# A change to a kernel

A Trainium2 kernel in raw Bass. Each change is traced through the code before it is run; then its result is given, and at the end why.

## The inputs

From the reference program:

~~~python
kernel_name = 'mk_seq_postln_d1_jaxref_r8_4d3ddc'
~~~

The reference program's inputs, by name, type and shape:

~~~text
L0_attn_x: float32 [16, 512, 128]
L0_attn_Wq: float32 [128, 128]
L0_attn_Wk: float32 [128, 128]
L0_attn_Wv: float32 [128, 128]
L0_attn_Wo: float32 [128, 128]
L0_attn_bo: float32 [128]
L0_ffn_gamma: float32 [128]
L0_ffn_beta: float32 [128]
L0_ffn_Wg: float32 [8, 128]
L0_ffn_W1: float32 [8, 128, 512]
L0_ffn_b1: float32 [8, 512]
L0_ffn_W2: float32 [8, 512, 128]
L0_ffn_b2: float32 [8, 128]
~~~

## The kernel

This version passes the check below. Parts that the changes do not touch are left out, as marked.

~~~python
from contextlib import ExitStack
import concourse.bass as bass
from concourse import mybir
F32 = mybir.dt.float32
F32R = mybir.dt.float32r
BF16 = mybir.dt.bfloat16
I32 = mybir.dt.int32
ALU = mybir.AluOpType
ACT = mybir.ActivationFunctionType
AX = mybir.AxisListType
P = 128
HD = 8
# ... lines 13 to 16 left out
class At:
    def __init__(self, value, parity, loop):
        self.value, self.parity, self.loop = value, parity % 2, loop
    def plus(self, k):
        return At(self.value + k, self.parity + k, self.loop)
    def exists(self, n):
        return self.loop or 0 <= self.value < n
# ... lines 24 to 27 left out
def need(eng, sem, per, b, n, passed=None):
    if b.loop or b.value * per + n > 0:
        if passed is None:
            eng.wait_ge(sem, b.value * per + n)
        else:
            wait_apart(eng, passed, sem, b.value * per + n)
def build_program(nc, x, wq, wk, wv, wo, bo, gamma, beta, wg, w1, b1, w2, b2, out):
    NB, S, D = x.shape
    E, _, F = w1.shape
    NH = D // HD
    QB = S // P
    FC = F // P
    T = NB * S
    TOPK = 2
    FIRST = (0, NB - 4, NB)
    SEG = [(FIRST[k + 1] - FIRST[k]) * S for k in range(2)]
# ... lines 44 to 48 left out
    PAIRS = 3 * NH - 5
    SCALE = float(HD) ** -0.5
    GH = 4
    UNITS = 3 * NH // 2
# ... lines 53 to 59 stand in the diff
    rows_d = nc.dram_tensor("rows_d", (BASE[1] + E * REG[1] + E * P, ROW), F32, kind="Internal").ap()
    y_d = nc.dram_tensor("y_d", (T * TOPK, D), F32, kind="Internal").ap()
# ... lines 62 to 68 stand in the diff
            return ctx.enter_context(nc.sbuf_tensor(name, shape, dt))
        def pb(name, shape):
            return ctx.enter_context(nc.psum_tensor(name, shape, F32))
        sems = {}
        def sem(name):
            if name not in sems:
                sems[name] = ctx.enter_context(nc.semaphore(name))
            return sems[name]
        kside = sb("kside", [P, 2, 2, NH // GH, S], F32R)
        qarea = sb("qarea", [P, 12, S], F32R)
        qside = [qarea[:, 4:8], qarea[:, 0:4]]
        qhl, khl = qarea[:, 8:10], qarea[:, 10:12]
        probs = sb("probs", [P, 4, 6 * S])
        vpad = sb("vpad", [P, 2, QB, NH, 32])
# ... lines 83 to 93 stand in the diff
        xc = sb("xc", [P, QB, D])
        xn = sb("xn", [P, 2, QB, TOPK, ROW])
        xnt = sb("xnt", [P, S])
        negmax = sb("negmax", [P, 2, QB, GH])
        mhl = sb("mhl", [P, QB, 2, 2, 2], F32R)
        mt = sb("mt", [2 * GH, S])
        wq_s, wk_s, wv_s, wo_s = (sb(n, [P, D]) for n in ("wq_s", "wk_s", "wv_s", "wo_s"))
        wgt = sb("wgt", [P, E])
        bo_b, gam_b, bet_b = (sb(n, [P, D]) for n in ("bo_b", "gam_b", "bet_b"))
# ... lines 103 to 137 left out
        ys = values_of[1][:, 0:RING * D].rearrange("p (r d) -> p r d", r=RING)
        xst = values_of[1][:, RING * D:RING * D + 4 * P].rearrange("p (r n) -> p r n", r=4)
# ... lines 140 to 145 left out
        y_t = flat[:, 0:8 * S].rearrange("p (r n) -> p r n", r=4)
        x2_t = flat[:, 8 * S:12 * S].rearrange("p (r n) -> p r n", r=4)
        z_t, o_t = (flat[:, 4 * S * k:4 * S * (k + 1)].rearrange("p (r q d) -> p r q d", r=4, q=QB) for k in (3, 4))
# ... lines 149 to 154 left out
        ps_v = pb("ps_v", [P, 512])
        ps_m = pb("ps_m", [P, 512])
        QSTART = [0, P, 2 * P, 3 * P]
        def of_unit(m, u):
            if u < 2:
                return probs[:, m % 4, 0:4 * S].rearrange("p (s n) -> p s n", s=2)[:, :, u * S:u * S + S - u * P]
            return probs[:, m % 4, 4 * S:6 * S].rearrange("p (s n) -> p s n", s=2)[:, :, 0:3 * P]
        def of_block(h, kb):
            c = (h % 2 * 2 + kb) * S if kb < 2 else (4 + h % 2) * S + (kb - 2) * 2 * P
            return probs[:, h // 2 % 4, c:c + S - kb * P]
# ... lines 165 to 174 stand in the diff
                return ps_m[:, 0:(QB + 1) * E]
            return ring[:, 0, 0, 3 * P:3 * P + (QB + 1) * E]
        IN_TURN = [MISC[h] for h in sorted(MISC)]
        HALF = P // 2
        RSTEP, SPARE, MSTEP = 8, 6, 16
        PLACED = (16 * 6, 16 * 6)
        def ready(stage):
            return sem("ready_" + stage)
        def freed(stage):
            return sem("freed_" + stage)
# ... lines 185 to 188 left out
        def turn_bank(n):
            return ps_m if n > ONE_BANK and n % 2 else ps_v
        def segment(n):
            return 0 if n < TILE0[1] else 1
        def expert_steps(i, h):
            if i.loop or i.value < NB or (i.value == NB and h < 5):
                return ()
            n = 2 * ((i.value - NB) * NH + h - 5)
# ... lines 197 to 199 left out
        def last_stage(n, part):
            b, rest = divmod(n - LAST0 - part, LAST_STEP)
# ... lines 202 to 206 left out
        def along(t, n):
            return t.unsqueeze(len(t.shape)).broadcast_to([*t.shape, n])
        def place_max(act, b, g):
            if not b.exists(NB):
                return
            need(act, freed("mT"), 4, b, g + 1, sem("act_passed"))
            act.dma_start(qside[b.parity][SPARE:P:MSTEP, g, :].bitcast(F32), mt[:, :]).then_inc(
                sem("max_placed"), 16)
        def load_heads(queue, t, w, done):
            for k in range(2):
                for p2 in range(2):
                    n = (8 * k + 4 * p2) * HD
                    of = w[:, 64 * k:64 * k + 64].rearrange("r (j p d) -> r p j d", j=GH, p=2)[:, p2]
                    queue.dma_start(t[:, n:n + GH * HD].rearrange("r (j d) -> r j d", j=GH), of).then_inc(
                        sem(done), 16)
        def store_side(sp, b, side, what, hl):
            name = "qk"[what]
            if hl == 0:
                need(sp, sem(name + "_high"), 1, b, 1, sem("sp_passed"))
                need(sp, sem(name + "_placed"), PLACED[what], b, -PLACED[what], sem("sp_passed"))
            else:
                need(sp, freed(name + "T"), 1, b, 1, sem("sp_passed"))
            sp.dma_start(qk_d[b.parity, what, hl], side[:, hl, :].bitcast(F32)).then_inc(
                sem(f"{name}_stored{hl}"), 16)
        def place_side(sp, b, what, hl):
            name = "qk"[what]
            need(sp, sem(f"{name}_stored{hl}"), 16, b, 16, sem("sp_passed"))
            for part in range(3):
                if ((0, 0, 1), (0, 1, 0))[what][part] != hl:
                    continue
                of = qk_d[b.parity, what, hl].rearrange("(g e y) n -> e y g n", e=2, y=2 * HD)
                for e in range(2):
                    row = 2 * part + e
                    to = kside[row:P:RSTEP, b.parity, e] if what else qside[b.parity][row:P:RSTEP]
                    sp.dma_start(to.bitcast(F32), of[e]).then_inc(sem(name + "_placed"), 16)
        def body_sp(sp, i):
            nxt, prev, ahead = i.plus(1), i.plus(-1), i.plus(2)
            if ahead.exists(NB):
                need(sp, sem("xbo_ready"), 1, i, 1, sem("sp_passed"))
                need(sp, ready("xT"), 1, i, 1, sem("sp_passed"))
                sp.dma_start(xin[:, ahead.parity], x_rows[bass.ds(ahead.value * S, S), :].rearrange(
                    "(i p) d -> p i d", p=P)).then_inc(sem(f"x_in{ahead.parity}"), 16)
            if nxt.exists(NB):
                if not i.loop and i.value < 1:
                    sp.wait_ge(sem("kside_set"), nxt.parity + 1)
                    sp.wait_ge(sem("qside_zero"), nxt.parity + 1)
                need(sp, sem("scores_ready"), UNITS, i, 0, sem("sp_passed"))
                if i.exists(NB):
                    need(sp, sem("max_scores"), AUNITS, i, 1, sem("sp_passed"))
                first = not i.loop and i.value < 0
                if i.loop or i.value > 0:
                    sp.dma_start(qside[nxt.parity][SPARE:P:MSTEP, :, :].bitcast(F32),
                                 kside[SPARE + 1:P:MSTEP, nxt.parity, 0].bitcast(F32)).then_inc(sem("q_cleared"), 16)
                store_side(sp, nxt, khl, 1, 0)
                store_side(sp, nxt, khl, 1, 1)
                place_side(sp, nxt, 1, 0)
                if not first:
                    store_side(sp, nxt, qhl, 0, 0)
                    store_side(sp, nxt, qhl, 0, 1)
                place_side(sp, nxt, 1, 1)
                if not first:
# ... lines 268 to 303 stand in the diff
            sp.dma_start(wgt[:, :], wg.rearrange("e d -> d e"),
                         allow_slow_non_contiguous=True).then_inc(sem("weights_in"), 16)
            sp.dma_start(b1_r[:, :], b1.rearrange("e (c p) -> (e c) p", p=P)).then_inc(sem("weights_in"), 16)
# ... lines 307 to 313 left out
            def load_experts(part):
                if part == 0:
# ... lines 316 to 320 left out
                    sp.wait_ge(ready("xT"), NB)
                    sp.dma_start(b2_b, b2.unsqueeze(0).broadcast_to([P, E, D])).then_inc(sem("experts_in"), 16)
# ... lines 323 to 349 left out
            def body(i):
                if not i.loop and i.value == NB - 1:
                    load_experts(0)
                body_sp(sp, i)
                if not i.loop and i.value == NB - 1:
                    load_experts(1)
                    pad_ends(0)
                    for m in range(AHEAD):
# ... lines 358 to 368 stand in the diff
                        for n in expert_steps(i, h):
                            load_tile(n + AHEAD)
            iterations(sp, body, first=0)
            def load_last(b):
# ... lines 373 to 379 left out
                sp.dma_start(y_t[:, b % 4], y_d[b * S * TOPK:(b + 1) * S * TOPK, :].rearrange(
                    "(p i) d -> p (i d)", p=P)).then_inc(sem(f"y_in{b % 4}"), 16)
                sp.dma_start(x2_t[:, b % 4], x2_d[b]).then_inc(sem(f"y_in{b % 4}"), 16)
            def store_last(b):
                sp.wait_ge(sem("o_ready"), b + 1)
                sp.dma_start(out_rows[b * S:(b + 1) * S, :].rearrange("(i p) d -> p i d", p=P),
# ... lines 386 to 403 left out
        def _(pool):
# ... lines 405 to 452 left out
            def body(i):
                nxt, prev, rb, late = i.plus(1), i.plus(-1), i.plus(-2), i.plus(-3)
                for h in range(NH):
# ... lines 456 to 463 left out
                    if late.exists(NB) and 6 <= h <= 13:
# ... lines 465 to 469 left out
                        pool.indirect_dma_start(
                            rows_d, bass.IndirectOffsetOnAxis(ap=slot[:, late.parity, k, q:q + 1], axis=0),
                            xn[:, late.parity, q, k, :], None).then_inc(sem("rows_sent"), 16)
                    if nxt.exists(NB) and h == 15:
                        need(pool, freed("wo"), 1, prev, 1, sem("pool_passed"))
                        need(pool, sem(f"x_in{nxt.parity}"), 8, nxt, 16 - 8 * nxt.parity, sem("pool_passed"))
                        if not i.loop and i.value < 0:
                            pool.wait_ge(sem("weights_in"), 16 * WEIGHTS)
                        pool.tensor_tensor(xbo[:, nxt.parity], xin[:, nxt.parity], across(bo_b[:], QB),
                                           ALU.add).then_inc(sem("xbo_ready"), 1)
                    if prev.exists(NB) and h == 14:
                        need(pool, sem("x1_ready"), 1, prev, 0, sem("pool_passed"))
                        rstd(pool, prev, 0)
                    if rb.exists(NB):
# ... lines 484 to 486 left out
                        if h == 4:
                            need(pool, sem("x2_stored"), 16, rb, 0, sem("pool_passed"))
                            pool.tensor_scalar(x2[:], x1[:], 2.0, None, ALU.mult).then_inc(sem("x2_ready"), 1)
                    for n in expert_steps(i, h):
                        send(n - 1)
            def send(n):
# ... lines 493 to 495 left out
                pool.indirect_dma_start(
                    y_d, bass.IndirectOffsetOnAxis(ap=xs[:, n % RING, D:D + 1].bitcast(I32), axis=0),
                    ys[:, n % RING, :], None, bounds_check=T * TOPK - 1,
                    oob_is_err=False).then_inc(sem(f"sent{n % RING}"), 16)
            def rstd(pool, b, which):
                need(pool, sem(f"var{which}"), 1, b, 1, sem("pool_passed"))
                v, r, s, t, n, m = (rs[:, which, k, :] for k in range(6))
                pool.tensor_scalar(n, mv[:, which, :, 0], -1.0, None, ALU.mult)
                for k, step in enumerate((
                        lambda: pool.tensor_scalar(v, mv[:, which, :, 1], EPS, None, ALU.add),
                        lambda: pool.tensor_tensor(r, v, halfneg[:], ALU.pow),
                        lambda: pool.tensor_tensor(s, r, r, ALU.mult),
                        lambda: pool.tensor_tensor(s, s, v, ALU.mult),
                        lambda: pool.tensor_scalar(s, s, -0.5, 1.5, ALU.mult, ALU.add),
                        lambda: pool.tensor_tensor(t, r, s, ALU.mult),
                        lambda: pool.tensor_tensor(m, n, t, ALU.mult))):
# ... lines 512 to 514 left out
            def make_rows(pool, b, part):
                if part == 0:
                    need(pool, sem("xc_ready"), 1, b, 1, sem("pool_passed"))
                    pool.tensor_tensor(xc[:], xc[:], across(gam_b[:], QB), ALU.mult).then_inc(sem("xn_steps"), 1)
                if part == 1:
                    need(pool, ready("nT"), 1, b.plus(-1), 0, sem("pool_passed"))
                    pool.tensor_copy(xn[:, b.parity, :, :, D].bitcast(I32), dest[:]).then_inc(sem("xn_steps"), 1)
                    need(pool, sem("xn_steps"), 4, b, 2, sem("pool_passed"))
                    pool.tensor_tensor(xn[:, b.parity, :, 0, 0:D], xc[:], across(bet_b[:], QB),
                                       ALU.add).then_inc(sem("xn_steps"), 1)
                    pool.tensor_scalar(dest[:], dest[:], float(TOPK * S), None, ALU.add).then_inc(sem("xn_steps"), 1)
                if part == 2:
                    need(pool, sem("xn_steps"), 4, b, 4, sem("pool_passed"))
                    pool.tensor_copy(xn[:, b.parity, :, 1, 0:D], xn[:, b.parity, :, 0, 0:D]).then_inc(
                        sem("xn_ready"), 1)
            iterations(pool, body)
            def zrstd(b):
# ... lines 532 to 536 left out
                pool.tensor_scalar(n, zmv[:, r, :, 0], -1.0, None, ALU.mult)
                for k, step in enumerate((
                        lambda: pool.tensor_scalar(v, zmv[:, r, :, 1], EPS, None, ALU.add),
                        lambda: pool.tensor_tensor(s, v, halfneg[:], ALU.pow),
                        lambda: pool.tensor_tensor(u, s, s, ALU.mult),
                        lambda: pool.tensor_tensor(u, u, v, ALU.mult),
                        lambda: pool.tensor_scalar(u, u, -0.5, 1.5, ALU.mult, ALU.add),
                        lambda: pool.tensor_tensor(t, s, u, ALU.mult),
                        lambda: pool.tensor_tensor(m, n, t, ALU.mult))):
# ... lines 546 to 548 left out
            for n in STEPS:
                send(n - 1)
                b = last_stage(n, 4)
                if b is not None:
                    zrstd(b)
        @block.scalar
        def _(act):
            load_heads(act, wq_s, wq, "wq_in")
            def body(i):
                nxt, prev, rb = i.plus(1), i.plus(-1), i.plus(-2)
                for h in range(NH):
                    if h == 4 and prev.exists(NB):
                        copy_u(act, prev, 1)
                    if h == 12 and i.exists(NB):
                        copy_u(act, i, 0)
                    for u in range(3):
                        if i.exists(NB):
                            if h % 4 == 0 and u == 0:
                                need(act, sem("pv_done"), 4, i, h // 4 - 1)
                            part = {(0, 0): 0, (0, 2): 1, (1, 1): 2}.get((h % 2, u))
                            if part is not None:
                                need(act, sem("scores_ready"), UNITS, i, 3 * (h // 2) + part + 1)
# ... lines 571 to 576 stand in the diff
                            normalize(rb, 0, 2 * h + u // 2, x1, ysum, "x1_ready")
                        if u != 1 and h in (5, 6) and rb.exists(NB):
                            if h == 5 and u == 0:
                                need(act, sem("xn_ready"), 1, rb, 0)
                            normalize(rb, 1, 2 * (h - 5) + u // 2, xc, x1, "xc_ready")
                        if u == 1:
                            middle(act, h, i, nxt, prev, rb)
                            if h % 4 == 2:
                                place_max(act, *((i, 1), (i, 2), (i, 3), (nxt, 0))[h // 4])
# ... lines 586 to 594 left out
            def copy_v(act, b):
                need(act, ready("v"), 1, b, 1)
                need(act, sem("pv_done"), 4, b.plus(-1), 0)
                if not b.loop and b.value == 0:
                    act.wait_ge(sem("vpad_set"), 1)
                of = ps_m[:].rearrange("p (a g j d) -> p a g j d", a=2 * QB, g=2, j=GH)
                to = vpad[:, b.parity].rearrange("p b (k g j) c -> p (b k) g j c", k=2, g=2)
                nc.scalar.activation(to[:, :, 0, :, 0:HD], of[:, :, 0], ACT.Copy)
                nc.scalar.activation(to[:, :, 1, :, 16:16 + HD], of[:, :, 1], ACT.Copy).then_inc(freed("v"), 1)
            def normalize(b, which, q, dst, src, done):
                if q == 0:
                    need(act, sem(f"rstd{which}"), 7, b, 7)
                ins = nc.scalar.activation(dst[:, q, :], src[:, q, :], ACT.Identity,
                                           bias=rs[:, which, 5, q:q + 1], scale=rs[:, which, 3, q:q + 1])
                if q == QB - 1:
# ... lines 610 to 625 stand in the diff
                        need(act, sem("q_stored1"), 16, nxt, 0)
                        nc.scalar.activation(qhl[:, 0], ps_m[:], ACT.Copy).then_inc(sem("q_high"), 1)
                        if not i.loop and i.value == -1:
                            place_first_q(act, nxt)
                    if h == 2:
                        need(act, ready("kT"), 1, nxt, 1)
                        need(act, sem("k_stored0"), 16, nxt, 0)
                        need(act, sem("k_stored1"), 16, nxt, 0)
                        nc.scalar.activation(khl[:, 0], ps_m[:], ACT.Copy).then_inc(sem("k_high"), 1)
                if rb.exists(NB):
                    if h == 10:
                        need(act, ready("nT"), 1, rb, 1)
                        need(act, ready("lg"), 1, rb, 0)
                        nc.scalar.activation(xnt[:], ps_m[:], ACT.Copy).then_inc(freed("nT"), 1)
                    if h == 15:
                        need(act, sem("route"), ROUTE, rb, 2)
                        nc.scalar.activation(rt[:, 2], rt[:, 1], ACT.Exp).then_inc(sem("gate_exp"), 1)
# ... lines 643 to 655 stand in the diff
                if n == 0:
                    act.wait_ge(sem("b1_ready"), 1)
                    act.wait_ge(sem("pv_done"), 4 * NB)
# ... lines 659 to 670 left out
            def last_norm(b, part):
                r = b % 4
                if part == 0:
# ... lines 674 to 676 left out
                for q in (2 * part, 2 * part + 1):
                    ins = nc.scalar.activation(o_t[:, r, q, :], z_t[:, r, q, :], ACT.Identity,
                                               bias=zrs[:, r, 5, q:q + 1], scale=zrs[:, r, 3, q:q + 1])
                if part == 1:
                    ins.then_inc(sem("o_ready"), 1)
            for n in STEPS:
                hidden(n)
                for part in range(2):
                    b = last_stage(n, 7 + part)
                    if b is not None:
                        last_norm(b, part)
        @block.tensor
        def _(pe):
            turn = {}
            def misc(i, name, off, place):
                b = i.plus(off)
                if not b.exists(NB):
                    return
                at = IN_TURN.index((name, off, place))
                for back in range(1, len(IN_TURN)):
                    n2, off2, place2 = IN_TURN[(at - back) % len(IN_TURN)]
                    b2_ = i.plus(off2 - (1 if at - back < 0 else 0))
# ... lines 699 to 705 stand in the diff
                for q in range(QB):
                    ins = pe.transpose(ps_m[:, q * P:(q + 1) * P], src(q), ident[:])
                return ins
            def st_xT(b, place):
                need(pe, sem(f"x_in{b.parity}"), 8, b, 16 - 8 * b.parity)
                return tr(lambda q: xin[:, b.parity, q, :])
            def st_kT(b, place):
                need(pe, freed("xT"), 1, b, 1)
                if not b.loop and b.value == 0:
                    pe.wait_ge(sem("wk_in"), 16 * 4)
                return pe.matmul(ps_m[:], wk_s[:], xt[:], start=True, stop=True)
            def st_qT(b, place):
                if not b.loop and b.value == 0:
                    pe.wait_ge(sem("wq_in"), 16 * 4)
                return pe.matmul(ps_m[:], wq_s[:], xt[:], start=True, stop=True)
            def st_v(b, place):
                if not b.loop and b.value == 0:
                    pe.wait_ge(sem("wv_in"), 16 * 4)
                for q in range(QB):
                    ins = pe.matmul(ps_m[:, q * P:(q + 1) * P], xt[:, q * P:(q + 1) * P], wv_s[:],
                                    start=True, stop=True)
                return ins
            def st_mT(b, g):
                need(pe, sem("max_split"), 8, b, 2 * g + 2)
                for q in range(QB):
# ... lines 731 to 744 stand in the diff
                    ins = pe.matmul(ps_m[:, q * P:(q + 1) * P], rows16[:, q * P:(q + 1) * P], wo_s[:],
                                    start=True, stop=True)
                return ins
            def st_nT(b, place):
                need(pe, sem("xn_steps"), 4, b, 4)
                return tr(lambda q: xn[:, b.parity, q, 0, 0:D])
            def spare(i, mb, h):
                b = i.plus(-2 if h == LG_STEP else -3)
# ... lines 753 to 756 left out
                    need(pe, sem("exp_done"), UNITS, i if i.exists(NB) else At(NB - 1, NB - 1, False),
                         3 * h // 2 + 1 if i.exists(NB) else UNITS)
                if not i.loop and i.value >= NB:
# ... lines 760 to 766 stand in the diff
                    need(pe, freed("nT"), 1, b, 1)
                    need(pe, sem("route"), ROUTE, b.plus(-1), 14)
                    in_spare = spare_of(b, 2)
# ... lines 770 to 772 left out
                    ins.then_inc(ready("lg"), 1)
# ... lines 774 to 776 left out
                pe.matmul(in_spare, lowerb[:], onehot[:].rearrange("p a e -> p (a e)"), start=True,
                          stop=False)
                for s in range(QB):
# ... lines 780 to 787 stand in the diff
                if not i.exists(NB):
                    return
                g, e, n = m // 2, m % 2, 3 * m + u
                if e == 0 and u == 0:
                    need(pe, sem("max_placed"), 16 * 4, i, 16 * (g + 1))
                mb = i if n < 14 else i.plus(1)
                if mb.exists(NB):
                    need(pe, sem("max_taken"), AUNITS, mb, (n + 11) if n < 14 else n - 13)
                else:
                    need(pe, sem("exp_done"), UNITS, i, n - 2)
                    if n == 3 * LG_STEP // 2 + 3:
                        need(pe, freed("lg"), 1, i.plus(-2), 1)
                for kb, q0, c0 in (((0, 0, 0),), ((1, P, P),), ((2, 2 * P, P), (3, 3 * P, 3 * P)))[u]:
                    for half in range(2):
                        rows = half_of(half)
                        ins = pe.matmul(ring[:, 2 * n % 3, half, c0:c0 + S - q0],
                                        kside[rows, i.parity, e, g, kb * P:(kb + 1) * P],
                                        qside[i.parity][rows, g, q0:S], start=True, stop=True)
                ins.then_inc(sem("scores_ready"), 1)
            def maxima(b, n, i, h):
# ... lines 808 to 811 left out
                if n == 0:
                    if not b.loop and b.value == 0:
# ... lines 814 to 818 left out
                sb_ = i if r else i.plus(-1)
# ... lines 820 to 825 left out
                blocks = (((3, S, 0),), ((2, 3 * P, 0),), ((0, 2 * P, 0), (1, 2 * P, 2 * P)))[n % 3]
                e, g = n // 3 % 2, n // 6
                for qb, nk, c0 in blocks:
                    for half in range(2):
                        rows = half_of(half)
                        pe.matmul(ring[:, (2 * n + 1) % 3, half, c0:c0 + nk],
                                  qside[b.parity][rows, g, qb * P:(qb + 1) * P],
                                  kside[rows, b.parity, e, g, 0:nk], start=(c0 == 0), stop=False)
                for c in range(2):
                    at = HALF * (1 - c)
                    for half in range(2):
                        rows = half_of(half)
                        to = ring[:, (2 * n + 1) % 3, half, :]
                        past = pastb[rows, at:at + P]
# ... lines 840 to 845 left out
                        ins = pe.matmul(to, diagb[rows, at:at + P], past, start=False, stop=(c == 1))
                ins.then_inc(sem("max_scores"), 1)
            def values(b, g, kbs):
                if not b.exists(NB):
                    return
                if kbs[0] == 0:
                    need(pe, sem("masked"), NH, b, GH * (g + 1))
                    if g == 0:
                        need(pe, freed("v"), 1, b, 1)
                    if g % 2 == 0:
                        need(pe, sem("u_copied"), 2, b, g // 2)
                for kb in kbs:
                    for j in range(GH):
                        h = GH * g + j
                        ins = pe.matmul(ps_v[32 * j:32 * j + 32, kb * P:S], vpad[:, b.parity, kb, h, :],
# ... lines 861 to 886 left out
            def first_tiles():
                pe.wait_ge(sem("weights_in"), 16 * WEIGHTS)
                pe.wait_ge(sem("max_taken"), AUNITS * NB)
                pe.wait_ge(sem("exp_done"), UNITS * NB)
                pe.wait_ge(sem("u_copied"), 2 * NB)
# ... lines 892 to 896 left out
            def turn_tile(n):
# ... lines 898 to 902 left out
                pe.transpose(turn_bank(n)[:, 0:P], xs[:, n % RING, 0:D], ident[:]).then_inc(
# ... lines 904 to 913 left out
            def second_product(n):
# ... lines 915 to 922 left out
                for c in range(FC):
                    ins = pe.matmul(ps_s[:, n % 2, 0:D], ht[:, n % 4, c, :],
# ... lines 925 to 938 left out
        def _(dve):
            dve.wait_ge(sem("ident_ready"), 1)
            def fill_kside(par):
                for e in range(2):
                    ins = nc.vector.tensor_copy(kside[:, par, e].rearrange("p g n -> p (g n)"),
                                                spare_ones[:, e:e + 1].broadcast_to([P, NH // GH * S]))
                ins.then_inc(sem("kside_set"), 1)
            of = ident[:, :].rearrange("p (h e l s) -> p s e h l", h=2, e=2, l=2)[:, SPARE]
            for e in range(2):
                nc.vector.tensor_reduce(spare_ones[:, e:e + 1], of[:, e], AX.XY, ALU.add).then_inc(
# ... lines 949 to 951 left out
            def maximum(b, n, part):
# ... lines 953 to 955 left out
                qb, nk, c0 = (((3, S, 0),), ((2, 3 * P, 0),), ((1, 2 * P, 2 * P), (0, P, 0)))[n % 3][part]
# ... lines 957 to 960 left out
                if n % 3 < 2 or part == 1:
# ... lines 962 to 964 left out
            def split_max(b, g, low):
                if not b.exists(NB):
                    return
                if not low:
                    need(dve, sem("max_taken"), AUNITS, b, 6 * (g + 1))
                    need(dve, ready("mT"), 4, b, g)
# ... lines 971 to 975 left out
            def copy_max(b, g):
                if not b.exists(NB):
                    return
                need(dve, ready("mT"), 4, b, g + 1)
                need(dve, sem("max_placed"), 64, b, 16 * g)
                nc.vector.tensor_copy(mt[:], ps_m[0:2 * GH, :]).then_inc(freed("mT"), 1)
            def low_part(b, side, name, high, stage):
# ... lines 983 to 998 stand in the diff
                ins.then_inc(sem("stats"), 1)
            def aggregate(b, which):
                need(dve, sem("stats"), 2, b, which + 1, sem("dve_passed"))
# ... lines 1002 to 1006 left out
            eq1, diff, ex, w1c, m1, rest, eq2, w2c, m2, place, p1, p2 = (rt[:, k] for k in range(12))
            def g(b, k):
                return gates[:, bass.ds(b.value * QB, QB), k]
            ROUTING = [
                lambda b: [V.tensor_reduce(best, lg[:], AX.X, ALU.max)],
                lambda b: [V.tensor_tensor(eq1, lg[:], along(best, E), ALU.is_equal),
                           V.tensor_tensor(diff, lg[:], along(best, E), ALU.subtract)],
                lambda b: [V.tensor_tensor(w1c, eq1, wtab[:], ALU.mult)],
                lambda b: [V.tensor_reduce(c1, w1c, AX.X, ALU.max)],
                lambda b: [V.tensor_tensor(m1, wtab[:], along(c1, E), ALU.is_equal)],
                lambda b: [V.scalar_tensor_tensor(out=rest, in0=m1, scalar=NEG, in1=lg[:], op0=ALU.mult,
                                                  op1=ALU.add)],
                lambda b: [V.tensor_reduce(v2, rest, AX.X, ALU.max)],
                lambda b: [V.tensor_tensor(eq2, rest, along(v2, E), ALU.is_equal),
                           V.tensor_tensor(d_best, v2, best, ALU.subtract)],
                lambda b: [V.tensor_tensor(w2c, eq2, wtab[:], ALU.mult)],
                lambda b: [V.tensor_reduce(c2, w2c, AX.X, ALU.max)],
                lambda b: [V.tensor_tensor(m2, wtab[:], along(c2, E), ALU.is_equal)],
                lambda b: [V.tensor_tensor(onehot[:, 0:QB, :], m1, m2, ALU.add)],
                lambda b: [V.tensor_tensor(place, spare_of(b, 3)[:, 0:QB * E].rearrange("p (q e) -> p q e", e=E),
                                           across(used[:], QB), ALU.add)],
                lambda b: [V.tensor_tensor(used[:], spare_of(b, 3)[:, QB * E:], used[:], ALU.add)],
                lambda b: [V.tensor_tensor(p1, m1, place, ALU.mult), V.tensor_tensor(p2, m2, place, ALU.mult)],
                lambda b: [V.tensor_reduce(z, ex, AX.X, ALU.add)],
                lambda b: [V.scalar_tensor_tensor(out=z, in0=z, scalar=1e-9, in1=e2, op0=ALU.mult, op1=ALU.add)],
                lambda b: [V.tensor_scalar(z, z, 1.0, None, ALU.add)],
                lambda b: [V.reciprocal(g(b, 0), z)],
                lambda b: [V.tensor_tensor(g(b, 1), e2, g(b, 0), ALU.mult)],
            ]
            assert len(ROUTING) == ROUTE
            def route(b, n):
# ... lines 1038 to 1040 left out
                if n == 0:
                    need(dve, freed("lg"), 1, b, 1)
                    if not b.loop and b.value == 0:
# ... lines 1044 to 1046 left out
                if n == 11:
                    need(dve, ready("rk"), 1, b, 0)
# ... lines 1049 to 1052 left out
                if n == 12:
                    need(dve, ready("rk"), 1, b, 1)
                ROUTING[n](b)[-1].then_inc(sem("route"), 1)
            def rows_of(b):
# ... lines 1057 to 1059 left out
                with nc.allow_low_precision(reason="row numbers, whole and under 2**24"):
                    V.tensor_reduce(slot[:, b.parity, 0], p1, AX.X, ALU.add)
                    V.tensor_reduce(slot[:, b.parity, 1], p2, AX.X, ALU.add).then_inc(sem("slot_ready"), 1)
            def body(i):
                nxt, prev, rb, late = i.plus(1), i.plus(-1), i.plus(-2), i.plus(-3)
                for h in range(NH):
                    mb, mg = (i, h // 4 + 2) if h < 8 else (i.plus(1), h // 4 - 2)
                    mu = 6 * mg + 3 * (h % 4 // 2)
                    gb, gg = ((i, 1), (i, 2), (i, 3), (nxt, 0))[h // 4]
                    for half in range(2):
                        at = 2 * h + half
                        if at in (2 * LG_STEP + 1, 2 * RK_STEP + 1) and mb.exists(NB):
                            need(dve, sem("max_scores"), AUNITS, mb, mu + 2)
                        if at == 2 * LG_STEP + 1 and rb.exists(NB):
                            need(dve, ready("lg"), 1, rb, 1)
                            V.tensor_copy(lg[:], spare_of(rb, 2)[:, 0:QB * E].rearrange(
                                "p (q e) -> p q e", e=E)).then_inc(freed("lg"), 1)
                        if at == 2 * RK_STEP + 1:
                            if not i.loop and late.value == FIRST[1]:
# ... lines 1079 to 1091 left out
                        if at >= 26:
                            route(rb, at - 26)
                        if at < 6:
                            route(late, 6 + at)
                        if at == 10:
                            route(late, 14)
                        if at == 11:
                            rows_of(late)
                        if 12 <= at < 17:
                            route(late, 3 + at)
                        if not i.loop and i.value == -1 and at == 8:
                            fill_kside(1)
                        if nxt.exists(NB):
                            if at == 7:
                                low_part(nxt, qhl, "q", "q_high", "qT")
# ... lines 1107 to 1115 stand in the diff
                                V.tensor_tensor(ysum[:], ps_m[:].rearrange("p (q d) -> p q d", q=QB),
                                                xbo[:, prev.parity], ALU.add).then_inc(freed("wo"), 1)
                            if at == 26:
                                need(dve, freed("wo"), 1, prev, 1)
                                statistics(prev, 0, ysum)
                            if at == 27:
                                aggregate(prev, 0)
                        if rb.exists(NB):
                            if at == 4:
                                need(dve, sem("x1_ready"), 1, rb, 1)
# ... lines 1126 to 1134 stand in the diff
                            if at == 12:
                                last_segment()
                            plan_part(1, at - 12)
                        for n in expert_steps(i, h)[half:half + 1]:
# ... lines 1139 to 1155 left out
            def plan_part(k, part):
# ... lines 1157 to 1160 left out
                if part == 0:
# ... lines 1162 to 1167 left out
                    V.tensor_scalar(coef, whole, -float(P), float(REG[k]), ALU.mult, ALU.add)
                    link(V.tensor_tensor_scan(ends, ones8, whole, 0.0, ALU.mult, ALU.add))
                    V.memset(expert, 0.0)
                    link(V.tensor_scalar(row, number, float(P), float(BASE[k]), ALU.mult, ALU.add))
                elif part <= E:
                    e = part - 1
                    V.tensor_scalar(past, number, ends[:, e:e + 1], coef[:, e:e + 1], ALU.is_ge, ALU.mult)
# ... lines 1175 to 1274 left out
~~~

## The check

Each version is built for the chip and then run in the instruction-level simulator with its race detector on. The run must end, and the outputs must be finite and agree with the reference within bounds. A version can fail by a data race, a semaphore race, a deadlock, NaN or inf, wrong values, a read of memory that it has not written, or a refusal by the build. The simulator fills memory that was never written with NaN and refuses most reads of bytes that still belong to an earlier tile. The race detector takes semaphore waits and drains, with what follows from them, as order. Queue order serves between TensorE's matmuls and transposes, except in the row-tile case below; on another engine it does not order a compute instruction's write after an earlier compute instruction's read, whatever the distance. It also counts as data races, when nothing orders them, two engines on one PSUM bank and 32-partition quadrant, reads included; two matmuls from different row tiles of one tiling mode into one bank and quadrant; and two Pool instructions in which different Q7 cores both read or both write the same 16 partitions, the cores being counted from each operand's start partition. A wait on an engine's compute instruction covers its earlier compute instructions. Most reads of SBUF or PSUM bytes last written under another tensor's name are refused, padding included.

## Change 1, to the kernel above

~~~diff
--- before.py
+++ after.py
@@ -53,7 +53,7 @@
     AUNITS = 3 * NH // 2
     ROUTE = 20
     RING = 12
-    WEIGHTS = 6
+    WEIGHTS = 5 + 8
     assert (S, D, NH, QB, FC, E) == (512, 128, 16, 4, 4, 8) and NB % 2 == 0
     x_rows = x.rearrange("b s d -> (b s) d")
     out_rows = out.rearrange("b s d -> (b s) d")
@@ -62,7 +62,7 @@
     qk_d = nc.dram_tensor("qk_d", (2, 2, 2, P, S), F32, kind="Internal").ap()
     w1_d = nc.dram_tensor("w1_d", (E, P, F), F32, kind="Internal").ap()
     w2_d = nc.dram_tensor("w2_d", (E, F, D), F32, kind="Internal").ap()
-    att_d = nc.dram_tensor("att_d", (16, HD, NH, S // 16), F32, kind="Internal").ap()
+    att_d = nc.dram_tensor("att_d", (2, 2, 2 * HD, 16, NH // 2, S // 16), F32, kind="Internal").ap()
     x2_d = nc.dram_tensor("x2_d", (NB, P, QB * D), F32, kind="Internal").ap()
     with ExitStack() as ctx:
         def sb(name, shape, dt=F32):
@@ -83,11 +83,9 @@
         xin = sb("xin", [P, 2, QB, D])
         xbo = sb("xbo", [P, 2, QB, D])
         xt = sb("xt", [P, S])
-        ucp = sb("ucp", [P, S])
-        urec = sb("urec", [P, QB, 8])
-        att = sb("att", [P, QB, D])
-        attt = sb("attt", [P, S])
+        ucp = sb("ucp", [P, 2, S])
         rows16 = sb("rows16", [P, S])
+        sums16 = sb("sums16", [P, S])
         ysum = sb("ysum", [P, QB, D])
         x1 = sb("x1", [P, QB, D])
         x2 = sb("x2", [P, QB, D])
@@ -165,10 +163,10 @@
         def diagonals(m, k):
             step = (S, 2 * P)[k]
             return probs[:, m % 4, 4 * S * k:4 * S * k + 4 * step].rearrange("p (a n) -> p a n", a=4)[:, :, 0:P]
-        PER = {"xT": 1, "qT": 1, "kT": 1, "v": 1, "mT": 4, "uT": 2, "aT": 1, "wo": 1, "nT": 1}
+        PER = {"xT": 1, "qT": 1, "kT": 1, "v": 1, "mT": 4, "wo": 1, "nT": 1}
         MISC = {0: ("xT", 1, 0), 1: ("mT", 0, 1), 2: ("kT", 1, 0), 3: ("qT", 1, 0), 4: ("v", 1, 0),
-                5: ("mT", 0, 2), 6: ("uT", -1, 1), 7: ("aT", -1, 0), 9: ("mT", 0, 3), 10: ("nT", -2, 0),
-                12: ("wo", -1, 0), 13: ("mT", 1, 0), 14: ("uT", 0, 0)}
+                5: ("mT", 0, 2), 9: ("mT", 0, 3), 10: ("nT", -2, 0),
+                12: ("wo", -1, 0), 13: ("mT", 1, 0)}
         LG_STEP, RK_STEP = 12, 4
         def spare_of(b, back):
             if not b.loop and b.value + back >= NB:
@@ -268,36 +266,44 @@
                     place_side(sp, nxt, 0, 0)
                     place_side(sp, nxt, 0, 1)
             if i.loop or i.value < NB:
+                store_attention(sp, prev, 1)
+                load_attention(sp, prev)
                 store_x2(sp, prev.plus(-1))
-                store_attention(sp, prev)
-                load_attention(sp, prev)
+                store_attention(sp, i, 0)
         def store_x2(sp, b):
             if not b.exists(NB):
                 return
             need(sp, sem("x2_ready"), 1, b, 1, sem("sp_passed"))
             sp.dma_start(x2_d[bass.ds(b.value, 1)].rearrange("a p n -> (a p) n"),
                          x2[:, :, :].rearrange("p q d -> p (q d)")).then_inc(sem("x2_stored"), 16)
-        def store_attention(sp, b):
+        def store_attention(sp, b, k):
             if not b.exists(NB):
                 return
-            need(sp, freed("aT"), 1, b, 1, sem("sp_passed"))
-            need(sp, sem("rows16_in"), 16, b, 0, sem("sp_passed"))
-            for d in range(HD):
-                sp.dma_start(att_d[:, d].rearrange("r h o -> h r o"),
-                             attt[d:P:HD, :].rearrange("h (r o) -> h r o", r=16)).then_inc(sem("att_stored"), 16)
+            need(sp, sem("u_copied"), 2, b, k + 1, sem("sp_passed"))
+            if k == 0:
+                need(sp, sem("rows16_in"), 64, b, -64, sem("sp_passed"))
+            for j in range(GH):
+                sp.dma_start(att_d[b.parity, :, :, :, GH * k + j].rearrange("a c r o -> (a c) r o"),
+                             ucp[32 * j:32 * j + 32, k].rearrange("p (r o) -> p r o", r=16)).then_inc(
+                    sem("att_stored"), 16)
         def load_attention(sp, b):
             if not b.exists(NB):
                 return
-            need(sp, sem("att_stored"), 16 * HD, b, 16 * HD, sem("sp_passed"))
+            need(sp, sem("att_stored"), 16 * 2 * GH, b, 16 * 2 * GH, sem("sp_passed"))
             need(sp, ready("wo"), 1, b, 0, sem("sp_passed"))
-            sp.dma_start(rows16[:, :], att_d.rearrange("r d h o -> (r d) (h o)")).then_inc(sem("rows16_in"), 16)
+            for what, t in ((0, rows16), (1, sums16)):
+                for a in range(2):
+                    sp.dma_start(t[:, :].rearrange("p (k a m) -> p a k m", k=2, a=2)[:, a],
+                                 att_d[b.parity, a, HD * what:HD * what + HD].rearrange(
+                                     "c r (k j) o -> (c r) k (j o)", k=2)).then_inc(sem("rows16_in"), 16)
         block = ctx.enter_context(nc.Block())
         @block.sync
         def _(sp):
             sp.dma_start(xin[:, 0], x_rows[0:S, :].rearrange("(i p) d -> p i d", p=P)).then_inc(sem("x_in0"), 16)
             load_heads(sp, wk_s, wk, "wk_in")
             load_heads(sp, wv_s, wv, "wv_in")
-            sp.dma_start(wo_s[:], wo).then_inc(sem("weights_in"), 16)
+            for d in range(HD):
+                sp.dma_start(wo_s[16 * d:16 * d + 16, :], wo[d:D:HD, :]).then_inc(sem("weights_in"), 16)
             body_sp(sp, At(-1, 1, False))
             for t, w in ((bo_b, bo), (gam_b, gamma), (bet_b, beta)):
                 sp.dma_start(t[:], w.unsqueeze(0).broadcast_to([P, D])).then_inc(sem("weights_in"), 16)
@@ -358,11 +364,11 @@
                         load_tile(m)
                 if not i.loop and i.value >= NB:
                     for h in range(NH):
+                        if h == 6:
+                            store_x2(sp, i.plus(-2))
                         if h == 5:
-                            store_x2(sp, i.plus(-2))
-                        if h == 8:
-                            store_attention(sp, i.plus(-1))
-                        if h == 11:
+                            store_attention(sp, i.plus(-1), 1)
+                        if h == 7:
                             load_attention(sp, i.plus(-1))
                         if h == 9 and i.value == NB + 2:
                             pad_ends(1)
@@ -571,6 +577,8 @@
                                 nc.scalar.activation(of_unit(h // 2, part),
                                                      ring[:, 2 * part % 3, :, (0, P, P)[part]:S],
                                                      ACT.Exp, scale=SCALE).then_inc(sem("exp_done"), 1)
+                        if h == 5 and u == 0 and nxt.exists(NB):
+                            copy_v(act, nxt)
                         if u != 1 and h in (0, 1) and rb.exists(NB):
                             if h == 0 and u == 0:
                                 need(act, sem("x2_ready"), 1, rb, 0)
@@ -610,16 +618,16 @@
                     ins.then_inc(sem(done), 1)
             def copy_u(act, b, k):
                 need(act, sem("pv_done"), 4, b, 2 * k + 2)
-                need(act, ready("uT"), 2, b, k)
-                nc.scalar.activation(ucp[:], ps_v[:], ACT.Copy).then_inc(sem("u_copied"), 1)
+                need(act, sem("att_stored"), 16 * 2 * GH, b, 16 * GH * (k - 1))
+                nc.scalar.activation(ucp[:, k].rearrange("p (r o) -> p o r", r=16),
+                                     ps_v[:].rearrange("p (o r) -> p o r", r=16), ACT.Copy).then_inc(
+                    sem("u_copied"), 1)
             def middle(act, h, i, nxt, prev, rb):
                 if nxt.exists(NB):
                     if h == 0:
                         need(act, ready("xT"), 1, nxt, 1)
                         need(act, ready("v"), 1, nxt, 0)
                         nc.scalar.activation(xt[:], ps_m[:], ACT.Copy).then_inc(freed("xT"), 1)
-                    if h == 4:
-                        copy_v(act, nxt)
                     if h == 3:
                         need(act, ready("qT"), 1, nxt, 1)
                         need(act, sem("q_stored0"), 16, nxt, 0)
@@ -643,13 +651,6 @@
                 if h == 3 and i.plus(-3).exists(NB):
                     need(act, sem("route"), ROUTE, i.plus(-3), 8)
                     nc.scalar.activation(rv[:, 4], rv[:, 3], ACT.Exp).then_inc(sem("gate_exp"), 1)
-                if prev.exists(NB):
-                    if h == 7:
-                        need(act, ready("aT"), 1, prev, 1)
-                        need(act, sem("att_stored"), 16 * HD, prev, 0)
-                        nc.scalar.activation(attt[:].rearrange("p (r o) -> p o r", r=16),
-                                             ps_m[:].rearrange("p (o r) -> p o r", r=16),
-                                             ACT.Copy).then_inc(freed("aT"), 1)
             def hidden(n):
                 if n >= NT:
                     return
@@ -699,7 +700,7 @@
                     if b2_.exists(NB):
                         need(pe, freed(n2), PER[n2], b2_, place2 + 1)
                         break
-                if not i.loop and i.value >= NB and (name, i.value) in (("uT", NB), ("nT", NB + 1)):
+                if not i.loop and i.value >= NB and (name, i.value) in (("nT", NB), ("nT", NB + 1)):
                     pe.wait_ge(sem("route"), ROUTE * (i.value - 3) + 14)
                 stages[name](b, place).then_inc(ready(name), 1)
             def tr(src):
@@ -731,14 +732,8 @@
                     ins = pe.transpose(ps_m[0:2 * GH, q * P:(q + 1) * P],
                                        mhl[:, q].bitcast(F32).rearrange("p a b c -> p (a b c)"), ident[:])
                 return ins
-            def st_uT(b, k):
-                need(pe, sem("u_copied"), 2, b, k + 1)
-                return tr(lambda q: ucp[:, q * P:(q + 1) * P])
-            def st_aT(b, place):
-                need(pe, freed("uT"), 2, b, 2)
-                return tr(lambda q: att[:, q, :])
             def st_wo(b, place):
-                need(pe, sem("rows16_in"), 16, b, 16)
+                need(pe, sem("rows_ready"), 1, b, 1)
                 if not b.loop and b.value == 0:
                     pe.wait_ge(sem("weights_in"), 16 * WEIGHTS)
                 for q in range(QB):
@@ -760,7 +755,7 @@
                     if h == LG_STEP and i.value == NB:
                         pe.wait_ge(freed("wo"), NB)
                     elif h == RK_STEP and i.value == NB:
-                        pe.wait_ge(freed("uT"), 2 * NB - 1)
+                        pe.wait_ge(freed("wo"), NB - 1)
                     elif h == RK_STEP:
                         pe.wait_ge(freed("lg"), b.value + 1)
                 if h == LG_STEP:
@@ -780,8 +775,7 @@
                     ins = pe.matmul(in_spare[:, (s + 1) * E:].rearrange("p (a e) -> p a e", e=E), onesb[:],
                                     across(onehot[:, s, :], QB - s), start=False, stop=(s == QB - 1))
                 ins.then_inc(ready("rk"), 1)
-            stages = dict(xT=st_xT, qT=st_qT, kT=st_kT, v=st_v, mT=st_mT, uT=st_uT, aT=st_aT, wo=st_wo,
-                          nT=st_nT)
+            stages = dict(xT=st_xT, qT=st_qT, kT=st_kT, v=st_v, mT=st_mT, wo=st_wo, nT=st_nT)
             def half_of(h):
                 return slice(HALF * (h % 2), HALF * (h % 2 + 1))
             def scores(i, m, u):
@@ -983,16 +977,13 @@
                 need(dve, sem(high), 1, b, 1)
                 nc.vector.tensor_tensor(side[:, 1], ps_m[:], side[:, 0].bitcast(F32),
                                         ALU.subtract).then_inc(freed(stage), 1)
-            def divide(b, k, second):
-                of = ps_m[:].rearrange("p (q a c) -> p q a c", q=QB, c=16)
-                if not second:
-                    need(dve, ready("uT"), 2, b, k + 1)
-                    nc.vector.reciprocal(urec[:], of[:, :, :, 8]).then_inc(sem("recip"), 1)
+            def divide(b, part):
+                if part == 0:
+                    need(dve, sem("rows16_in"), 64, b, 64)
+                    nc.vector.reciprocal(sums16[:], sums16[:]).then_inc(sem("recip"), 1)
                 else:
-                    need(dve, sem("recip"), 2, b, k + 1)
-                    need(dve, ready("aT"), 1, b, 0)
-                    nc.vector.tensor_tensor(att[:, :, 64 * k:64 * k + 64].rearrange("p q (a d) -> p q a d", d=HD),
-                                            of[:, :, :, 0:HD], along(urec[:], HD), ALU.mult).then_inc(freed("uT"), 1)
+                    need(dve, sem("recip"), 1, b, 1)
+                    nc.vector.tensor_tensor(rows16[:], rows16[:], sums16[:], ALU.mult).then_inc(sem("rows_ready"), 1)
             def statistics(b, which, src):
                 for q in range(QB):
                     ins = nc.vector.bn_stats(stats[:, which, q, :], src[:, q, :])
@@ -1107,9 +1098,8 @@
                             if at == 4:
                                 low_part(nxt, khl, "k", "k_high", "kT")
                         if prev.exists(NB):
-                            if at == 13:
-                                divide(prev, 1, False)
-                                divide(prev, 1, True)
+                            if at in (21, 22):
+                                divide(prev, at - 21)
                             if at == 24:
                                 need(dve, ready("wo"), 1, prev, 1)
                                 need(dve, sem("xbo_ready"), 1, prev, 1)
@@ -1126,9 +1116,6 @@
                                 statistics(rb, 1, x1)
                             if at == 5:
                                 aggregate(rb, 1)
-                        if i.exists(NB) and at == 29:
-                            divide(i, 0, False)
-                            divide(i, 0, True)
                         if not i.loop and i.value == NB - 1 and 18 <= at < 20 + E:
                             plan_part(0, at - 18)
                         if not i.loop and i.value == NB + 2 and 12 <= at < 14 + E:
~~~

### Trace

1. The hunks in order, without judgement.
- `WEIGHTS` goes from 6 to 13.
- `att_d` becomes (2,2,16,16,8,32), indexed by batch parity.
- `ucp` gets two halves. `urec`, `att` and `attt` go, and `sums16` comes.
- `PER` and `MISC` lose uT and aT.
- The tail of `body_sp` is reordered: store(prev,1), load(prev), x2, store(i,0).
- `store_attention` and `load_attention` are rewritten on `att_stored` and `rows16_in`. `wo_s` is loaded in eight permuted pieces.
- The drain iterations use h = 5, 6, 7.
- `copy_v` moves to h=5, u=0. `copy_u` permutes and waits on `att_stored`. The aT copy is removed.
- TensorE: the route guard, the `st_wo` wait, the RK guard and the stage table change.
- DVE: `divide` is rewritten and placed at at=21 and 22. The old calls go.

2. Weights count. Eight `wo_s` DMAs, plus bo, gamma, beta, `wgt` and `b1_r`, make 13. Both the pool and TensorE wait for 16*13, which is the full total.

3. Row permutation. `wo_s[16*d+r]` holds `wo[8*r+d]`. The load writes `(c r)`, so `rows16` partition 16d+r holds component d of token residue r, and the old contraction row was 8r+d. The two operands agree.

4. Column permutation. `copy_u` puts token 16o+r at column 32r+o. A store takes 32 partitions as (a c) = 2x16, and slot 4k+j. The load writes column 256k+128a+32j+o, so head 8k+4a+j sits at 32*head+o. `copy_v` uses the same (k g j) head order. Shapes: the store is [32,16,32] on both sides and the load [128,2,128]. The merged DRAM strides are regular (c 4096, r 256; k 128, j 32). This closes.

5. Denominators. `sums16` takes rows 8..15 of each 16, whereas the old `of[:, :, :, 8]` used only row 8. Are vpad columns 9..15 and 25..31 ones? If they were zero, `reciprocal` would give inf. The lines that fill `vpad` are left out, and `copy_v` writes only 0:8 and 16:24. This stays open and cannot carry the verdict.

6. Space. Per partition, `ucp` adds 2048 B and `sums16` 2048 B. `att` and `attt` free 4096 B and `urec` 128 B. Net use falls.

7. ps_m turn order. `mT(i,3)` at 9 now follows `mT(i,2)`, and `mT(nxt,0)` at 13 follows wo. `xT` at 0 looks back to `mT(i,0)`. Each waits for `freed(...)`. In iteration NB, RK at h=4 uses ps_m, and the last user is wo(NB-2), covered by `freed("wo") >= NB-1`. The next misc is nT at 10, and the guard `("nT", NB)` keeps the route wait there. The waits that went with uT and aT have their replacements.

8. `copy_v` at h=5, u=0 keeps `ready("v")` and the `pv_done` wait. TensorE wants `freed("v")` only for mT at its step 5, while `place_max` comes at ScalarE h=6. No cycle appears.

9. Does SP deadlock? In body i, store(prev,1) needs ScalarE h=4 and load(prev) needs wo(i-2). Store_x2 needs pool h=4, and store(i,0) needs ScalarE h=12. TensorE's wo at h=12 and DVE's at=21 need only load(prev), issued before the last of these. In iteration NB the order h=5, 7 does the same for NB-1. No cycle.

10. `rows16` and `sums16`. The load waits for `ready("wo") >= b`, so wo(b-1) has read `rows16`, and `rows_ready` put both DVE operations before it. DVE waits for 64b+64, a full total: load b+1 needs wo(b). The in-place reciprocal is separated from the multiply by `recip >= b+1`.

11. `att_d` reuse. Store(b,0) waits `rows16_in >= 64b-64`, which is loads through b-2. Load b-1 may be in flight, yet it was issued only after wo(b-2), hence after all 64 of b-2. That partial value is unambiguous.

12. `ucp` half 1. `copy_u(b,1)` waits for 128b. Store(b,0) is issued after SP's own `att_stored >= 128b` in load(b-1), so none of its increments can stand in for an older one. Closed.

13. `ucp` half 0. `copy_u(b,0)` waits for `128b - 64`. Take b=1: the value is 64. Batch 0 issues four DMAs from half 0 at the end of SP body 0, then four from half 1 in body 1 after `u_copied >= 2`. All eight add 16 to `att_stored`. Does SP wait for the first four before issuing the last four? `store_attention(prev,1)` has only the `u_copied` wait, and `copy_u(0,1)` waits for 0. The k/q waits between them are on other semaphores. So, unless another path orders the stores, 64 can be made of parts of all eight while a half-0 DMA is still reading. The Trainium skill's DMA page states that DMAs in flight on one semaphore can fill each other's count, and that a queue gives no completion order.

14. Is that closed by another path before ScalarE h=12 of body 1? The full count 128 is waited for by SP's load, which reaches DVE through `rows16_in` at at=21. wo at TensorE step 12 takes it through `rows_ready`. ScalarE at h=12 has waited `pv_done >= 6`, and scores unit 17 needed `max_taken` of the next batch at 4, which is maximum unit 3, in DVE step 10, whose first half is at=20. That unit seems to precede the at=21 divide. Where group 1's value matmuls sit in TensorE order is left out, so an accidental cover is possible.

15. A middle trip, b=5: the wait is 576, with 512 complete and eight more DMAs up to 640. It is the same ambiguity, so it recurs in every batch after the first. The other partial count, `max_placed`, is serialised by `copy_max`.

16. Weighing. Addressing, counts, turn order and progress hold. The unseen `vpad` fill is a separate risk, towards inf. The printed fault is the half-0 wait of 128b-64 on a semaphore that half-1 stores also raise. It surfaces first as a wait that different increments can meet, with an overwrite of `ucp` under a DMA read behind it. The forecast is a semaphore race, tempered by the hidden TensorE order.

Verdict before the run: it fails with a semaphore race (chance of passing: 37 in 100).

### Result

The version failed with a semaphore race.

~~~text
SemaphoreRace: Activation (I-7515) waits for semaphore $127 att_stored >= 1856, which can be met by SP (I-846) (incremented it to 1808), SP (I-847) (incremented it to 1824), SP (I-848) (incremented it to 1840), SP (I-849) (incremented it to 1856) and also by SP (I-871) (incremented it to 1872), SP (I-872) (incremented it to 1888), SP (I-873) (incremented it to 1904), SP (I-874) (incremented it to 1920): on hardware the wait may pass after either.
~~~

## Trying a fix

Step 13 found this. The 1856 that ScalarE awaits is `128b - 64` at b=15 in `copy_u`. I-846 to I-849 are batch 14's half-0 stores, 1808 to 1856. I-871 to I-874 are its half-1 stores, 1872 to 1920, issued without waiting for the former.

~~~diff
--- before.py
+++ after.py
@@ -283,4 +283,6 @@
             if k == 0:
                 need(sp, sem("rows16_in"), 64, b, -64, sem("sp_passed"))
+            else:
+                need(sp, sem("att_stored"), 16 * 2 * GH, b, 16 * GH, sem("sp_passed"))
             for j in range(GH):
                 sp.dma_start(att_d[b.parity, :, :, :, GH * k + j].rearrange("a c r o -> (a c) r o"),
~~~

SP now awaits `128b + 64` before the half-1 stores, so their increments follow all four that `copy_u` counts. The half-0 stores of b were issued in the preceding SP body, so no cycle arises. Totals, other waits and space stay as they were. The `rows16_in` and half-1 waits already have such an order. What remains is what the race may have hidden: the unseen `vpad` fill behind `reciprocal`, and the drain's turn order. Chance of passing: 80 in 100.

The patched version gave wrong values.

~~~text
output 0 (16, 512, 128): relative error 6.841e-01 (under 2e-2 is asked for); farthest at (12, 72, 111): -2.2289490699768066 for 2.626582145690918
~~~

### A second try, on top of the first

The first try's race is gone; a value fault it hid now shows. `load_heads` reads a weight as `(j p d)` and writes it at `(8 * k + 4 * p2) * HD`, so internal slot 8k+4a+j holds head 8k+2j+a. The old `divide` undid this: partition 32j+16a became column group 2j+a. The changed `load_attention` writes column 256k+128a+32j+o, the internal order. The old `rows16` columns were `(h o)` over true heads, and each column is an output token, so six blocks of 32 in every eight are swapped; step 4's closing of this was wrong. Token 72, in the message, lies in block 2, where head 4 lands. The column must be 256k+64j+32a+o. With s=4k+j that is 64s+32a+o, a change of the load view alone.

~~~diff
--- before.py
+++ after.py
@@ -296,7 +296,7 @@
             for what, t in ((0, rows16), (1, sums16)):
                 for a in range(2):
-                    sp.dma_start(t[:, :].rearrange("p (k a m) -> p a k m", k=2, a=2)[:, a],
+                    sp.dma_start(t[:, :].rearrange("p (s a o) -> p a s o", s=8, a=2)[:, a],
                                  att_d[b.parity, a, HD * what:HD * what + HD].rearrange(
-                                     "c r (k j) o -> (c r) k (j o)", k=2)).then_inc(sem("rows16_in"), 16)
+                                     "c r s o -> (c r) s o")).then_inc(sem("rows16_in"), 16)
         block = ctx.enter_context(nc.Block())
         @block.sync
~~~

Both sides of the load are now [128, 8, 32] with regular strides, and the two values of `a` still cover every column of `rows16` and `sums16`. Numerators and sums move alike, so `divide` still pairs them. The DMA count, semaphore totals and space stay the same. The earlier run gave finite values, which speaks against zero denominators. The risk left is a smaller value fault in a line left out. Chance of passing: 93 in 100.

The patched version passed the check.

The pass confirms both patches together: the race was already gone in the second run, and the load view ends the wrong values. The second was not tested without the first, and the patched version was not run on a chip. The first patch gives up the overlap between a batch's half-0 and half-1 stores; the second changes no wait. "six blocks of 32 in every eight are swapped" is inexact: they move in two cycles of three.

## Why change 1 failed

The race's deciding rule is in the Trainium skill's DMA page: DMAs in flight that share a semaphore can fill each other's count, and issue order gives no completion order. An increment that a wait did not count is harmless when it is ordered after the wait or after the increments that the wait counted. Before the change the ScalarE copy waited for whole batches: `16 * HD` times b, all eight stores of each earlier batch, and SP's load waited for the full total before the next batch's stores.

On a chip the partial wait does not by itself show that the half-0 stores have finished, so, unless another path orders them, ScalarE can overwrite `ucp[:, 0]` under a DMA's read. That overlap is possible rather than shown, since TensorE's order is partly left out.

The second fault has its own rule. A contraction may take its rows in any order that both operands share, as `wo_s` and `rows16` do. The columns of `rows16` become output tokens, so their head order is part of the result. The removed `divide` was what restored it.

The trace in hindsight. The forecast of a semaphore race was right, for the right cause, but the version held a second fault, wrong values, that the trace missed. Step 13 decided the first. Step 14 rested on left-out TensorE order. Step 15's "it recurs in every batch after the first" is not borne out: the message names only the wait of b = 15, and whether another path orders the stores in earlier batches, b = 1 of step 13 included, is not settled here.

Step 4 is false in "head 8k+4a+j sits at 32*head+o": it took agreement with `copy_v` for enough and did not follow `load_heads`, which had already permuted the heads. So "Addressing" does not belong among what step 16 says holds.

Step 8 is false in "only for mT at its step 5": `values` with g == 0 also waits for `freed("v")`.

The pass of the patched version settles step 5's doubt, since it keeps the same `vpad` and the same `reciprocal`.

To carry over. When a change splits a buffer into halves that are stored by separate DMAs on one semaphore, check for each wait for a partial total that the increments it does not count are ordered after that wait or after the increments it counts; a wait between the two groups of stores gives the second order. When a reordering stage is removed, check which permuted weight load it used to undo.
